# Routed experts: order of scatter-adds and row gathers on GpSimd, and timing of the last expert's output stage on VectorE

A Trainium2 kernel in raw Bass, reviewed for correctness before it was run.

## The reference

~~~python
import numpy as np
import jax
import jax.numpy as jnp
def _softmax(x, axis=-1):
    return jax.nn.softmax(x, axis=axis)
def _gelu(x):
    return jax.nn.gelu(x, approximate=True)
def _silu(x):
    return jax.nn.silu(x)
def _sigmoid(x):
    return jax.nn.sigmoid(x)
def _layernorm(x, axis=-1, eps=1e-05):
    m = jnp.mean(x, axis=axis, keepdims=True)
    v = jnp.var(x, axis=axis, keepdims=True)
    return (x - m) / jnp.sqrt(v + eps)
def _scatter_add(tgt, idx, src, axis=0):
    return tgt.at[idx].add(src)
def _segment_sum(src, seg, n):
    return jax.ops.segment_sum(src, seg, n)
kernel_name = 'mk_gnn_ffn_d1_gnn_r32_7790d2'
def setup_inputs(seed: int=0):
    np.random.seed(seed)
    _w = jnp.asarray
    def _rec_inputs():
        import jax
        import jax.numpy as jnp
        _gk = jax.random.key(seed)
        x = -0.000202 + 1 * jax.random.normal(jax.random.fold_in(_gk, 1), (3125, 256), jnp.float32)
        src = jax.random.randint(jax.random.fold_in(_gk, 2), (50000,), 0, 3125, jnp.int32)
        dst = jax.random.randint(jax.random.fold_in(_gk, 3), (50000,), 0, 3125, jnp.int32)
        _o = jnp.argsort(dst, stable=True)
        src = src[_o]
        dst = dst[_o]
        edge_attr_4 = 0.00121237 + 1.00026 * jax.random.normal(jax.random.fold_in(_gk, 12), (50000, 4), jnp.float32)
        edge_attr_8 = jax.random.uniform(jax.random.fold_in(_gk, 13), (50000, 8), jnp.float32, 0.0, 1)
        node_vec1 = jax.random.uniform(jax.random.fold_in(_gk, 14), (3125, 1), jnp.float32, 0.0, 1)
        return (x, src, dst, edge_attr_4, edge_attr_8, node_vec1)
    x, src, dst, edge_attr_4, edge_attr_8, node_vec1 = _rec_inputs()
    def _L0_gnn_setup():
        import jax, jax.numpy as jnp
        import numpy as np
        N = 25000
        E = 12500
        MUL = 64
        NB = 8
        RN = 64
        NUM_NEIGH = 16.0
        INV_SQRT3 = 1.0 / np.sqrt(3.0)
        def _forward(node_input, node_attr, edge_attr, edge_length_embedded, W_sc0, W_sc1, W_lin1_0, W_lin1_1, fc_w0, fc_w1, W_lin2_0, W_lin2_1, edge_src, edge_dst):
            Nn = node_input.shape[0]
            z = node_attr
            x0 = node_input[:, :MUL]
            x1 = node_input[:, MUL:].reshape(Nn, MUL, 3)
            inv_m = 1.0 / np.sqrt(MUL)
            s0 = x0 @ W_sc0 * z * inv_m
            s1 = jnp.einsum('nuc,uv->nvc', x1, W_sc1) * z[:, :, None] * inv_m
            h0 = x0 @ W_lin1_0 * z * inv_m
            h1 = jnp.einsum('nuc,uv->nvc', x1, W_lin1_1) * z[:, :, None] * inv_m
            hid = jax.nn.silu(edge_length_embedded @ fc_w0 / np.sqrt(NB))
            w = hid @ fc_w1 / np.sqrt(RN)
            wA, wB, wC, wD = (w[:, :MUL], w[:, MUL:2 * MUL], w[:, 2 * MUL:3 * MUL], w[:, 3 * MUL:])
            xs0 = h0[edge_src]
            xs1 = h1[edge_src]
            sh0 = edge_attr[:, :1]
            sh1 = edge_attr[:, 1:4]
            midA = wA * xs0 * sh0
            midD = wD * jnp.einsum('euc,ec->eu', xs1, sh1) * INV_SQRT3
            midB = (wB * xs0)[:, :, None] * sh1[:, None, :]
            midC = wC[:, :, None] * xs1 * sh0[:, None, :]
            mid0 = jnp.concatenate([midA, midD], axis=1)
            mid1 = jnp.concatenate([midB, midC], axis=1)
            inv_nb = 1.0 / np.sqrt(NUM_NEIGH)
            y0 = jax.ops.segment_sum(mid0, edge_dst, num_segments=Nn) * inv_nb
            y1 = jax.ops.segment_sum(mid1.reshape(mid1.shape[0], -1), edge_dst, num_segments=Nn).reshape(Nn, 2 * MUL, 3) * inv_nb
            inv_2m = 1.0 / np.sqrt(2 * MUL)
            o0 = y0 @ W_lin2_0 * z * inv_2m
            o1 = jnp.einsum('nuc,uv->nvc', y1, W_lin2_1) * z[:, :, None] * inv_2m
            c_s = np.float32(np.sin(np.pi / 8.0))
            c_x = np.float32(np.cos(np.pi / 8.0))
            out0 = c_s * s0 + c_x * o0
            out1 = c_s * s1 + c_x * o1
            return jnp.concatenate([out0, out1.reshape(Nn, 3 * MUL)], axis=1)
        key = jax.random.key(seed)
        ks = jax.random.split(key, 14)
        f32 = jnp.float32
        return {'node_input': jax.random.normal(ks[0], (N, 4 * MUL), f32), 'node_attr': jnp.ones((N, 1), f32), 'edge_src': jax.random.randint(ks[1], (E,), 0, N, dtype=jnp.int32), 'edge_dst': jax.random.randint(ks[2], (E,), 0, N, dtype=jnp.int32), 'edge_attr': jax.random.normal(ks[3], (E, 4), f32), 'edge_length_embedded': jax.random.uniform(ks[4], (E, NB), f32), 'W_sc0': jax.random.normal(ks[5], (MUL, MUL), f32), 'W_sc1': jax.random.normal(ks[6], (MUL, MUL), f32), 'W_lin1_0': jax.random.normal(ks[7], (MUL, MUL), f32), 'W_lin1_1': jax.random.normal(ks[8], (MUL, MUL), f32), 'fc_w0': jax.random.normal(ks[9], (NB, RN), f32), 'fc_w1': jax.random.normal(ks[10], (RN, 4 * MUL), f32), 'W_lin2_0': jax.random.normal(ks[11], (2 * MUL, MUL), f32), 'W_lin2_1': jax.random.normal(ks[12], (2 * MUL, MUL), f32)}
    _L0_gnn_all = _L0_gnn_setup()
    _L0_gnn_in = {k: v for k, v in _L0_gnn_all.items() if k in ('W_sc0', 'W_sc1', 'W_lin1_0', 'W_lin1_1', 'fc_w0', 'fc_w1', 'W_lin2_0', 'W_lin2_1')}
    del _L0_gnn_all
    def _L0_ffn_setup():
        import jax, jax.numpy as jnp
        import numpy as np
        B, S, D, F, E, K = (8, 64, 256, 1024, 8, 2)
        key = jax.random.key(seed)
        ks = jax.random.split(key, 10)
        s = 0.02
        return {'x': jax.random.normal(ks[0], (B, S, D), dtype=jnp.float32), 'Wr': jax.random.normal(ks[1], (D, E), dtype=jnp.float32) * s, 'W1s': jax.random.normal(ks[2], (D, F), dtype=jnp.float32) * s, 'b1s': jnp.zeros((F,), dtype=jnp.float32), 'W2s': jax.random.normal(ks[3], (F, D), dtype=jnp.float32) * s, 'b2s': jnp.zeros((D,), dtype=jnp.float32), 'W1p': jax.random.normal(ks[4], (E, D, F), dtype=jnp.float32) * s, 'b1p': jnp.zeros((E, F), dtype=jnp.float32), 'W2p': jax.random.normal(ks[5], (E, F, D), dtype=jnp.float32) * s, 'b2p': jnp.zeros((E, D), dtype=jnp.float32)}
    _L0_ffn_all = _L0_ffn_setup()
    _L0_ffn_in = {k: v for k, v in _L0_ffn_all.items() if k in ('Wr', 'W1s', 'b1s', 'W2s', 'b2s', 'W1p', 'b1p', 'W2p', 'b2p')}
    del _L0_ffn_all
    return {'x': x, 'src': src, 'dst': dst, 'edge_attr_4': edge_attr_4, 'edge_attr_8': edge_attr_8, 'node_vec1': node_vec1, 'L0_gnn_W_sc0': _L0_gnn_in['W_sc0'], 'L0_gnn_W_sc1': _L0_gnn_in['W_sc1'], 'L0_gnn_W_lin1_0': _L0_gnn_in['W_lin1_0'], 'L0_gnn_W_lin1_1': _L0_gnn_in['W_lin1_1'], 'L0_gnn_fc_w0': _L0_gnn_in['fc_w0'], 'L0_gnn_fc_w1': _L0_gnn_in['fc_w1'], 'L0_gnn_W_lin2_0': _L0_gnn_in['W_lin2_0'], 'L0_gnn_W_lin2_1': _L0_gnn_in['W_lin2_1'], 'L0_ffn_Wr': _L0_ffn_in['Wr'], 'L0_ffn_W1s': _L0_ffn_in['W1s'], 'L0_ffn_b1s': _L0_ffn_in['b1s'], 'L0_ffn_W2s': _L0_ffn_in['W2s'], 'L0_ffn_b2s': _L0_ffn_in['b2s'], 'L0_ffn_W1p': _L0_ffn_in['W1p'], 'L0_ffn_b1p': _L0_ffn_in['b1p'], 'L0_ffn_W2p': _L0_ffn_in['W2p'], 'L0_ffn_b2p': _L0_ffn_in['b2p']}
def reference(x, src, dst, edge_attr_4, edge_attr_8, node_vec1, L0_gnn_W_sc0, L0_gnn_W_sc1, L0_gnn_W_lin1_0, L0_gnn_W_lin1_1, L0_gnn_fc_w0, L0_gnn_fc_w1, L0_gnn_W_lin2_0, L0_gnn_W_lin2_1, L0_ffn_Wr, L0_ffn_W1s, L0_ffn_b1s, L0_ffn_W2s, L0_ffn_b2s, L0_ffn_W1p, L0_ffn_b1p, L0_ffn_W2p, L0_ffn_b2p):
    import jax
    import jax.numpy as jnp
    def _L0_gnn_ref(node_input, node_attr, edge_src, edge_dst, edge_attr, edge_length_embedded, W_sc0, W_sc1, W_lin1_0, W_lin1_1, fc_w0, fc_w1, W_lin2_0, W_lin2_1):
        import jax, jax.numpy as jnp
        import numpy as np
        N = 25000
        E = 12500
        MUL = 64
        NB = 8
        RN = 64
        NUM_NEIGH = 16.0
        INV_SQRT3 = 1.0 / np.sqrt(3.0)
        def _forward(node_input, node_attr, edge_attr, edge_length_embedded, W_sc0, W_sc1, W_lin1_0, W_lin1_1, fc_w0, fc_w1, W_lin2_0, W_lin2_1, edge_src, edge_dst):
            Nn = node_input.shape[0]
            z = node_attr
            x0 = node_input[:, :MUL]
            x1 = node_input[:, MUL:].reshape(Nn, MUL, 3)
            inv_m = 1.0 / np.sqrt(MUL)
            s0 = x0 @ W_sc0 * z * inv_m
            s1 = jnp.einsum('nuc,uv->nvc', x1, W_sc1) * z[:, :, None] * inv_m
            h0 = x0 @ W_lin1_0 * z * inv_m
            h1 = jnp.einsum('nuc,uv->nvc', x1, W_lin1_1) * z[:, :, None] * inv_m
            hid = jax.nn.silu(edge_length_embedded @ fc_w0 / np.sqrt(NB))
            w = hid @ fc_w1 / np.sqrt(RN)
            wA, wB, wC, wD = (w[:, :MUL], w[:, MUL:2 * MUL], w[:, 2 * MUL:3 * MUL], w[:, 3 * MUL:])
            xs0 = h0[edge_src]
            xs1 = h1[edge_src]
            sh0 = edge_attr[:, :1]
            sh1 = edge_attr[:, 1:4]
            midA = wA * xs0 * sh0
            midD = wD * jnp.einsum('euc,ec->eu', xs1, sh1) * INV_SQRT3
            midB = (wB * xs0)[:, :, None] * sh1[:, None, :]
            midC = wC[:, :, None] * xs1 * sh0[:, None, :]
            mid0 = jnp.concatenate([midA, midD], axis=1)
            mid1 = jnp.concatenate([midB, midC], axis=1)
            inv_nb = 1.0 / np.sqrt(NUM_NEIGH)
            y0 = jax.ops.segment_sum(mid0, edge_dst, num_segments=Nn) * inv_nb
            y1 = jax.ops.segment_sum(mid1.reshape(mid1.shape[0], -1), edge_dst, num_segments=Nn).reshape(Nn, 2 * MUL, 3) * inv_nb
            inv_2m = 1.0 / np.sqrt(2 * MUL)
            o0 = y0 @ W_lin2_0 * z * inv_2m
            o1 = jnp.einsum('nuc,uv->nvc', y1, W_lin2_1) * z[:, :, None] * inv_2m
            c_s = np.float32(np.sin(np.pi / 8.0))
            c_x = np.float32(np.cos(np.pi / 8.0))
            out0 = c_s * s0 + c_x * o0
            out1 = c_s * s1 + c_x * o1
            return jnp.concatenate([out0, out1.reshape(Nn, 3 * MUL)], axis=1)
        return _forward(node_input, node_attr, edge_attr, edge_length_embedded, W_sc0, W_sc1, W_lin1_0, W_lin1_1, fc_w0, fc_w1, W_lin2_0, W_lin2_1, edge_src, edge_dst)
    def _L0_ffn_ref(x, Wr, W1s, b1s, W2s, b2s, W1p, b1p, W2p, b2p):
        import jax, jax.numpy as jnp
        import numpy as np
        B, S, D, F, E, K = (8, 64, 256, 1024, 8, 2)
        gelu = lambda t: jax.nn.gelu(t, approximate=False)
        shared = gelu(x @ W1s + b1s) @ W2s + b2s
        rw = jax.nn.softmax(x @ Wr, axis=-1)
        topw, topi = jax.lax.top_k(rw, K)
        topw = topw / jnp.sum(topw, axis=-1, keepdims=True)
        mask = jnp.sum(jax.nn.one_hot(topi, E, dtype=topw.dtype) * topw[..., None], axis=-2)
        h = gelu(jnp.einsum('bsd,edf->bsef', x, W1p) + b1p)
        priv = jnp.einsum('bsef,efd->bsed', h, W2p) + b2p
        routed = jnp.einsum('bsed,bse->bsd', priv, mask)
        return shared + routed
    x = x + _L0_gnn_ref(_layernorm(x, axis=-1), node_vec1, src, dst, edge_attr_4, edge_attr_8, L0_gnn_W_sc0, L0_gnn_W_sc1, L0_gnn_W_lin1_0, L0_gnn_W_lin1_1, L0_gnn_fc_w0, L0_gnn_fc_w1, L0_gnn_W_lin2_0, L0_gnn_W_lin2_1)
    x = x + _L0_ffn_ref(_layernorm(x, axis=-1)[None], L0_ffn_Wr, L0_ffn_W1s, L0_ffn_b1s, L0_ffn_W2s, L0_ffn_b2s, L0_ffn_W1p, L0_ffn_b1p, L0_ffn_W2p, L0_ffn_b2p)[0]
    return x
_drawn_inputs = setup_inputs
def setup_inputs(seed=0):
    import zlib
    import numpy as np
    out = dict(_drawn_inputs(seed))
    spreads = {'L0_ffn_b1s': (0.0, 0.1),
     'L0_ffn_b2s': (0.0, 0.1),
     'L0_ffn_b1p': (0.0, 0.337),
     'L0_ffn_b2p': (0.0, 0.1)}
    factors = {}
    for name, (base, spread) in spreads.items():
        noise = np.random.default_rng([zlib.crc32(name.encode()), seed]).standard_normal(out[name].shape)
        drawn = base * np.exp(spread * noise) if base else spread * noise
        out[name] = jnp.asarray(drawn.astype(out[name].dtype))
    for name, factor in factors.items():
        out[name] = (out[name] * factor).astype(out[name].dtype)
    return out
~~~

## The kernel before

This version passed the check below.

Parts that the change does not touch are left out, as marked.

~~~python
from contextlib import ExitStack
import numpy as np
import concourse.bass as bass
from concourse import mybir
ALU = mybir.AluOpType
ACT = mybir.ActivationFunctionType
F32 = mybir.dt.float32
F32R = mybir.dt.float32r
I32 = mybir.dt.int32
AX_X = mybir.AxisListType.X
P = 128
NODES, FEAT, EDGES = 3125, 256, 50000
MUL, NB, RN, NUM_NEIGH = 64, 8, 64, 16.0
HID, EXPERTS = 1024, 8
EPS = 1e-5
NT = -(-NODES // P)
NPAD = NT * P
GROUP = 5
NG = NT // GROUP
C = 4
STEP = C * P
T = -(-EDGES // STEP)
EPAD = T * STEP
HALF = P // 2
TOK = 256
SUB = TOK // P
LEAST = 3
TILES = 2 * NPAD // TOK + 2 + LEAST * (EXPERTS - 2)
PIECES = 8
PLACES = (TILES + 2) * SUB
SLOTS = P * PLACES
KC = FEAT // P
FC = HID // P
SH = GROUP * P
SHH = SH // 2
WW = KC * HID + FC * FEAT
assert NG * GROUP == NT and T % 2 == 0
C_S = float(np.float32(np.sin(np.pi / 8.0)))
C_X = float(np.float32(np.cos(np.pi / 8.0)))
INV_M = 1.0 / float(np.sqrt(MUL))
OUT_SCALE = C_X / float(np.sqrt(2 * MUL)) / float(np.sqrt(NUM_NEIGH))
# ... lines 42 to 44 left out
def gnn_moe_kernel(nc, x, src_t, dst_t, dst_w, sh_t, ele_t, z_t, w_sc0, w_sc1, w_l0, w_l1, fc0, fc1, w_20, w_21,
                   w_r, w1, b1, w2, b2, out):
    def dram(name, shape, dt=F32):
        return nc.dram_tensor(name, shape, dt, kind="Internal").ap()
# ... lines 49 to 55 left out
    with ExitStack() as whole:
        def keep(name, shape, dt=F32):
            return whole.enter_context(nc.sbuf_tensor(name, shape, dt))
# ... lines 59 to 68 left out
        wlo0 = keep("x_wlo0", [P, WW], F32R)
        b1_sb = keep("x_b1", [P, EXPERTS + 1, FC])
        cols_hi = keep("cols_hi", [P, KC, SH], F32R)
        cols_lo = keep("cols_lo", [P, KC, SH], F32R)
        w_in, whi_done, wlo_done = (whole.enter_context(nc.semaphore(n)) for n in ("w_in", "whi_done", "wlo_done"))
        with ExitStack() as graph:
            def gkeep(name, shape, dt=F32):
                return graph.enter_context(nc.sbuf_tensor(name, shape, dt))
# ... lines 77 to 79 left out
            with ExitStack() as edges:
                def ekeep(name, shape, dt=F32):
                    return edges.enter_context(nc.sbuf_tensor(name, shape, dt))
# ... lines 83 to 95 left out
def chain_of(eng, sem):
    done = [0]
    def link(ins):
        done[0] += 1
        ins.then_inc(sem, 1)
        eng.wait_ge(sem, done[0])
    return link
def node_block(nc, v):
# ... lines 104 to 111 left out
    EW = NB * EPAD // P
    assert EW <= WW and NG % 2 == 1
    with ExitStack() as ctx:
        def sb(name, shape, dt=F32):
            return ctx.enter_context(nc.sbuf_tensor(name, shape, dt))
        def pb(name):
            return ctx.enter_context(nc.psum_tensor(name, [P, 512], F32))
        def sem(name):
            return ctx.enter_context(nc.semaphore(name))
# ... lines 121 to 229 left out
        def _(dve):
            link = chain_of(dve, dve_step)
            def normalize(g, tile):
                dve.wait_ge(x_ready, g + 1)
                dve.sem_inc(passed, 1)
                for j in range(GROUP):
                    ins = nc.vector.bn_stats(stats[:, j, :], x_sb[:, at(tile + j), :].rearrange("p o f -> p (o f)"))
                ins.then_inc(stats_done, 1)
                dve.wait_ge(stats_done, g + 1)
# ... lines 239 to 245 left out
                for j in range(GROUP):
                    dve.wait_ge(turned, g * GROUP + j + 1)
                    row = x_sb[:, at(tile + j), :].rearrange("p o f -> p (o f)")
                    nc.vector.tensor_scalar(xn[:, j, 0:MUL], row[:, 0:MUL], mv[:, j, 0:1], rstd[:, j:j + 1],
                                            ALU.subtract, ALU.mult)
# ... lines 251 to 262 left out
            nc.vector.tensor_reduce(span[:, 1:2], dst_f[:], AX_X, ALU.max).then_inc(span_done, 1)
            with dve.Fori(0, NG - 1) as h:
                normalize(h + 1, (h + 1) * GROUP)
            dve.wait_ge(tab_in, 48)
# ... lines 267 to 282 left out
        def _(act):
# ... lines 284 to 287 left out
            for pair in range(2):
                for half, (lin, own) in enumerate([(w_l0, w_sc0), (w_l1, w_sc1)] if pair == 0
                                                  else [(w_l1, w_sc1)] * 2):
                    rows = slice(MUL * half, MUL * half + MUL)
                    act.dma_start(wpair[rows, pair, MUL * half:MUL * half + MUL], lin).then_inc(w_in, 16)
# ... lines 293 to 310 left out
            def group(h, q, more):
                g = h * 2 + q
                for j in range(GROUP):
# ... lines 314 to 317 left out
                    copy_rows(g, q, j)
                    if j == 1 and more:
                        square_root(g + 1)
                first = act.snap(g * GROUP) if more else g * GROUP
                act.wait_ge(h_ready, (g + 1) * GROUP)
                act.dma_start(h_tab.rearrange("(t p) f -> p t f", p=P)[:, at(first, GROUP), :],
                              x_sb[:, at(first, GROUP), :]).then_inc(h_out, 16)
            square_root(0)
            act.wait_ge(zscaled, 1)
            act.sem_inc(xT_ready, 2)
            act.sem_inc(s_ready, 2)
            copy_columns(0, 0, 0)
            with act.Fori(0, NG // 2) as h:
                for q in range(2):
                    group(h, q, True)
# ... lines 333 to 335 left out
        def _(pe):
# ... lines 337 to 363 left out
            turn(0, 0, 0)
            with pe.Fori(0, NG // 2) as h:
                for q in range(2):
                    group(h * 2 + q, q, True)
            group(NG - 1, 0, False)
def edge_block(nc, v):
# ... lines 370 to 373 left out
    with ExitStack() as ctx:
        def sb(name, shape, dt=F32):
            return ctx.enter_context(nc.sbuf_tensor(name, shape, dt))
        def pb(name):
            return ctx.enter_context(nc.psum_tensor(name, [P, 512], F32))
        def sem(name):
            return ctx.enter_context(nc.semaphore(name))
# ... lines 381 to 411 left out
        def _(sp):
# ... lines 413 to 416 left out
            R = sp.value_load(rounds_i[0:1, 0:1], min_val=1, max_val=NPAD // P)
            with sp.Fori(0, R) as r:
                with sp.Fori(0, T // 2) as k:
                    for p in range(2):
                        t = k * 2 + p
# ... lines 422 to 431 left out
        def _(pool):
# ... lines 433 to 437 left out
            R = pool.value_load(rounds_i[0:1, 0:1], min_val=1, max_val=NPAD // P)
            with pool.Fori(0, R) as r:
                with pool.Fori(0, T // 2) as k:
                    for p in range(2):
                        t = k * 2 + p
# ... lines 443 to 456 left out
        def _(act):
            R = act.value_load(rounds_i[0:1, 0:1], min_val=1, max_val=NPAD // P)
# ... lines 459 to 473 left out
            act.sem_inc(hots_done, 2)
            with act.Fori(0, R) as r:
                silu(r, 0, 0)
                silu(r, 1, 1)
                scale_hot(r, 0, 0)
                with act.Fori(0, T // 2 - 1) as k:
                    for p in range(2):
                        silu(r, k * 2 + p + 2, p)
# ... lines 482 to 484 left out
        def _(dve):
# ... lines 486 to 491 left out
            R = dve.value_load(rounds_i[0:1, 0:1], min_val=1, max_val=NPAD // P)
# ... lines 493 to 519 left out
            def add_y(r, j, p):
# ... lines 521 to 523 left out
                dve.wait_ge(y_done, r * T + j + 2)
                for lo, tile in ((0, low_tile), (HALF, high_tile)):
                    acc = y_sb[lo:lo + HALF, at(tile), :, :].rearrange("p o a u -> p (o a u)")
                    ins = nc.vector.tensor_tensor(acc, acc, psY[p][lo:lo + HALF, :], ALU.add)
                ins.then_inc(y_done, 1)
            with dve.Fori(0, R) as r:
                base = setup_links + r * 12
                n = [0]
# ... lines 532 to 559 left out
                products(r, 0, 1, 1)
                with dve.Fori(0, T // 2 - 2) as k:
                    for q in range(2):
                        t = k * 2 + 1 + q
# ... lines 564 to 578 left out
        def _(pe):
            R = pe.value_load(rounds_i[0:1, 0:1], min_val=1, max_val=NPAD // P)
# ... lines 581 to 595 left out
            def segment(r, j, p):
# ... lines 597 to 608 left out
                ins.then_inc(seg_done, 1)
            with pe.Fori(0, R) as r:
                hidden(r, 0, 0, 0)
                hidden(r, 0, 1, 1)
                radial(r, 0, 0)
                with pe.Fori(0, T // 2 - 1) as k:
                    for p in range(2):
                        t = k * 2 + p
# ... lines 617 to 622 left out
def update_block(nc, v):
# ... lines 624 to 626 left out
    WP = WW // (NG - 1)
    assert NG % 2 == 1 and WP * (NG - 1) == WW
    with ExitStack() as ctx:
        def sb(name, shape, dt=F32):
            return ctx.enter_context(nc.sbuf_tensor(name, shape, dt))
        def pb(name):
            return ctx.enter_context(nc.psum_tensor(name, [P, 512], F32))
        def sem(name):
            return ctx.enter_context(nc.semaphore(name))
# ... lines 636 to 670 left out
        def _(sp):
# ... lines 672 to 683 left out
            for g in range(NG):
                sp.wait_ge(x_in[g], 16)
                sp.sem_inc(x_ready, 1)
            def store_rows(g, first):
                sp.wait_ge(xn_done, (g + 1) * GROUP)
                for src, dst in ((x_sb[:, at(first, GROUP), :], xnew_d), (xn[:], xn_d)):
                    sp.dma_start(dst[0:NPAD, :].rearrange("(t p) f -> p t f", p=P)[:, at(first, GROUP), :], src
                                 ).then_inc(rows_out, 16)
                sp.wait_ge(rows_out, 32 * (g + 1))
# ... lines 693 to 699 left out
            store_rows(0, 0)
            with sp.Fori(0, NG // 2) as h:
                for q in range(2):
                    first = sp.snap((h * 2 + q + 1) * GROUP)
                    first_col = sp.snap((h * 2 + q) * SH)
                    store_cols(h * 2 + q, q, first_col)
                    store_rows(h * 2 + q + 1, first)
            sp.wait_ge(b1_in, 16)
        @block.gpsimd
        def _(pool):
            with pool.Fori(0, NG) as g:
                for j in range(GROUP):
                    pool.wait_ge(turned, g * GROUP + j + 1)
# ... lines 713 to 715 left out
        def _(dve):
# ... lines 717 to 744 left out
            def normalize(g, first_group):
# ... lines 746 to 753 left out
                dve.wait_ge(rows_free, g + 1)
                if not first_group:
                    dve.wait_ge(x_turned, g * GROUP)
                for j in range(GROUP):
                    nc.vector.tensor_scalar(xn[:, j, :], x_sb[:, at(g * GROUP + j), :].rearrange("p o f -> p (o f)"),
                                            mv[:, j, 0:1], rstd[:, j:j + 1], ALU.subtract, ALU.mult
                                            ).then_inc(xn_done, 1)
                if not first_group:
                    dve.wait_ge(whi_part, g)
                    part = at((g - 1) * WP, WP)
# ... lines 764 to 769 left out
            def first_stage(g, q, columns):
# ... lines 771 to 777 left out
                statistics(g, GROUP - 1)
                normalize(g, not columns)
            first_stage(0, 0, False)
            with dve.Fori(0, NG // 2) as h:
                for q in range(2):
                    first_stage(h * 2 + q + 1, 1 - q, True)
# ... lines 784 to 788 left out
        def _(act):
# ... lines 790 to 826 left out
            act.sem_inc(whi_done, 1)
            with act.Fori(0, NG // 2) as h:
                for q in range(2):
                    b = h * 2 + q
# ... lines 831 to 849 left out
        def _(pe):
# ... lines 851 to 861 left out
            def mix(g, q, j):
# ... lines 863 to 865 left out
                for c in range(4):
                    o = MUL * (c + 1) if c < 3 else 0
                    ins = nc.tensor.matmul(psO[i][:, o:o + MUL], yT[:, i, P * c:P * c + P], w2[:, c, :],
                                           start=True, stop=True)
# ... lines 870 to 903 left out
            for j in range(GROUP):
# ... lines 905 to 908 left out
                mix(0, 0, j)
            with pe.Fori(0, NG // 2) as h:
                for q in range(2):
                    b = h * 2 + q
# ... lines 913 to 922 left out
def route_steps(nc, v, sb, dve, link, psR, psT):
    logits, pos_i, meta_i, counts_i = v["logits"], v["pos_i"], v["meta_i"], v["counts_i"]
    E = EXPERTS
    TALL = [P, NT, E]
# ... lines 927 to 950 left out
    DOUBLINGS = (NT - 1).bit_length()
# ... lines 952 to 963 left out
    def best_value(k):
        values = rest if k else gate
        link(nc.vector.tensor_reduce(best[k][:], values[:], AX_X, ALU.max))
        link(nc.vector.tensor_tensor(same[:], values[:], wide(best[k][:]), ALU.is_equal))
# ... lines 968 to 1034 left out
def load_w2(eng, raw, w2, e, sem):
    eng.dma_start(raw[:, KC * HID:].rearrange("p (k f) -> p k f", k=FC),
                  w2[at(e)].rearrange("o (k p) f -> p (o k) f", p=P)).then_inc(sem, 16)
def expert_blocks(nc, v):
    with ExitStack() as ctx:
        def sb(name, shape, dt=F32):
            return ctx.enter_context(nc.sbuf_tensor(name, shape, dt))
# ... lines 1042 to 1045 left out
        slot_index = sb("x_slot_index", [P, SUB], I32)
        meta_all = sb("x_meta_all", [P, TILES + 2, SUB, 2], I32)
        o_out, rows_in, index_set, gather_go, w1_in, w2_in = (ctx.enter_context(nc.semaphore(n)) for n in (
            "o_out", "rows_in", "index_set", "gather_go", "w1_in", "w2_in"))
# ... lines 1050 to 1062 left out
def down_product(nc, ps, hhi, hlo, whi, wlo, f):
    for n, (h, w) in enumerate(((hhi, whi), (hhi, wlo), (hlo, whi))):
        ins = nc.tensor.matmul(ps, h, w2_part(w, f), start=(f == 0 and n == 0), stop=(f == FC - 1 and n == 2))
    return ins
def shared_block(nc, v):
# ... lines 1068 to 1070 left out
    with ExitStack() as ctx:
        def sb(name, shape, dt=F32):
            return ctx.enter_context(nc.sbuf_tensor(name, shape, dt))
        def pb(name):
            return ctx.enter_context(nc.psum_tensor(name, [P, 512], F32))
        def sem(name):
            return ctx.enter_context(nc.semaphore(name))
        xhi, xlo = v["cols_hi"], v["cols_lo"]
        xnew = sb("s_xnew", [P, GROUP, FEAT])
        hf = [sb(f"s_hf{i}", [P, SHH]) for i in range(4)]
        hhi = sb("s_hhi", [P, FC, SH], F32R)
        hlo = sb("s_hlo", [P, FC, SH], F32R)
        biased = sb("s_biased", [P, 2, FEAT])
        ob = sb("s_ob", [P, GROUP, FEAT])
        TALL = [P, NT, EXPERTS]
# ... lines 1086 to 1107 left out
        WP = WW // (NG - 1)
        UP = 2 * FC
        @block.sync
        def _(sp):
            def load_xnew(tile):
                sp.dma_start(xnew[:], xnew_d.rearrange("(t p) f -> p t f", p=P)[:, at(tile, GROUP), :]
                             ).then_inc(xnew_in, 16)
            def store(tile):
                sp.dma_start(out[0:NPAD, :].rearrange("(t p) f -> p t f", p=P)[:, at(tile, GROUP), :], ob[:]
                             ).then_inc(o_out, 16)
            def load_columns(h, col):
# ... lines 1119 to 1132 left out
            sp.sem_inc(ob_free, 1)
            with sp.Fori(1, NG - 1) as h:
                col = sp.snap(h * SH)
                tile = sp.snap(h * GROUP)
                before = sp.snap((h - 1) * GROUP)
                load_columns(h, col)
                sp.wait_ge(ob_done, (h + 1) * GROUP + 1)
                store(before)
                load_xnew(tile)
                sp.wait_ge(o_out, (h + 1) * 16)
                sp.sem_inc(ob_free, 1)
# ... lines 1144 to 1149 left out
        def _(pool):
# ... lines 1151 to 1153 left out
            def turn_of(n):
                points = [(up_done, i, 0) for i in range(1, UP, 2)] + [(up_done, UP, 0)] * 2
                points += [(down_done, 0, j) for j in (1, 2, 2, 3, 4)]
                g, (what, i, j) = 1 + n // len(points), points[n % len(points)]
                pool.wait_ge(what, g * UP + i if j == 0 else g * GROUP + j + GROUP)
            pool.wait_ge(placed, 1)
            for t in range(NT):
                g = t // GROUP
                if t % GROUP == 0 and g > 1:
                    pool.wait_ge(sent[g % 2], 32 * GROUP * (g // 2))
                for k in range(2):
# ... lines 1165 to 1176 left out
        def _(act):
# ... lines 1178 to 1182 left out
            def hidden(g):
# ... lines 1184 to 1197 left out
                high(UP - 1)
            with act.Fori(0, NG - 1) as h:
                hidden(h)
                act.wait_ge(w_in, 64)
# ... lines 1202 to 1207 left out
        def _(dve):
# ... lines 1209 to 1217 left out
            def rows_ready(g):
# ... lines 1219 to 1221 left out
                dve.wait_ge(ob_free, g + 1)
            def output(g, j):
                t = g * GROUP + j
                dve.wait_ge(down_done, t + 1 + GROUP)
# ... lines 1226 to 1250 left out
            for j in range(GROUP):
# ... lines 1252 to 1262 left out
                if j == 4:
                    slots()
                output(0, j)
            place()
            with dve.Fori(0, NG - 1) as h:
                g = h + 1
                for i in range(UP):
                    low(g, i)
                rows_ready(g)
                output(g, 0)
                dve.wait_ge(whi_part, h + 1)
                part = at(h * WP, WP)
                nc.vector.tensor_tensor(wlo[1][:, part], raw[:, part], whi[1][:, part].bitcast(F32), ALU.subtract
                                        ).then_inc(wlo_part, 1)
                for j in range(1, GROUP):
                    output(g, j)
            dve.wait_ge(wlo_part, NG - 1)
            dve.sem_inc(wlo_done, 1)
        @block.tensor
        def _(pe):
            pe.sem_inc(down_done, GROUP)
            def up(g, i):
                f, half = i // 2, i % 2
                pe.wait_ge(gelu_done, g * UP + i + 1)
                up_product(nc, psA[i % 4][:, 0:SHH], whi[0], wlo[0],
                           lambda k, half=half: xhi[:, k, SHH * half:SHH * half + SHH],
                           lambda k, half=half: xlo[:, k, SHH * half:SHH * half + SHH], f).then_inc(up_done, 1)
            def down(g, j):
                t = g * GROUP + j
                pe.wait_ge(ob_done, t + 1 if j == 0 else t)
                for f in range(FC):
                    if j == 0:
                        pe.wait_ge(hlo_done, g * UP + 2 * f + 2 + 4)
# ... lines 1296 to 1306 left out
            for j in range(GROUP):
                down(0, j)
            with pe.Fori(0, NG - 1) as h:
                g = h + 1
                pe.wait_ge(xT_in, 32 * g)
# ... lines 1312 to 1326 left out
def routed_block(nc, v):
# ... lines 1328 to 1330 left out
    with ExitStack() as ctx:
        def sb(name, shape, dt=F32):
            return ctx.enter_context(nc.sbuf_tensor(name, shape, dt))
        def pb(name):
            return ctx.enter_context(nc.psum_tensor(name, [P, 512], F32))
        def sem(name):
            return ctx.enter_context(nc.semaphore(name))
        index = [sb(f"q_index{m}", [P, 1], I32) for m in range(SUB)]
        xhi = sb("q_xhi", [P, 2, KC, TOK], F32R)
        xlo = sb("q_xlo", [P, 2, KC, TOK], F32R)
        hf = [sb(f"q_hf{i}", [P, TOK]) for i in range(FC)]
        hhi = sb("q_hhi", [P, FC, TOK], F32R)
        hlo = sb("q_hlo", [P, FC, TOK], F32R)
        biased = sb("q_biased", [P, SUB, FEAT])
        ob = [sb(f"q_ob{m}", [P, FEAT]) for m in range(SUB)]
        psA = [pb(f"q_psA{i}") for i in range(4)]
        psB = ctx.enter_context(nc.psum_tensor("q_psB", [P, 2, 512 // FEAT, FEAT], F32))
        psX = pb("q_psX")
        rows_in, w1_in, w2_in = v["rows_in"], v["w1_in"], v["w2_in"]
        added, add_go, ob_free = sem("q_added"), sem("q_add_go"), sem("q_ob_free")
        begun, turned, split_go = sem("q_begun"), sem("q_turned"), sem("q_split_go")
        xhi_done, xlo_done = sem("q_xhi_done"), sem("q_xlo_done")
        w1_hi, w1_lo, w2_hi, w2_lo = sem("q_w1_hi"), sem("q_w1_lo"), sem("q_w2_hi"), sem("q_w2_lo")
        up_done, gelu_done, hhi_done, hlo_done = sem("q_up_done"), sem("q_gelu_done"), sem("q_hhi_done"), sem("q_hlo_done")
        down_done, biased_done, ob_done = sem("q_down_done"), sem("q_biased_done"), sem("q_ob_done")
        block = ctx.enter_context(nc.Block())
        HALF_W = PIECES // 2
        def within(value, most=TILES - 1):
            return nc.s_assert_within(value, 0, most, skip_runtime_bounds_check_because=
                                      "the experts' tiles add up to TILES at most")
        def extent(eng, e):
            n = eng.value_load(counts_i[0:1, e:e + 1], min_val=LEAST, max_val=TILES)
            first = eng.value_load(counts_i[0:1, EXPERTS + e:EXPERTS + e + 1], min_val=LEAST * e, max_val=TILES - LEAST)
            return n, first
        def further(eng, n, first, tile):
            with eng.Fori(2, n) as i:
                tile(within(first + i))
        def piece(w, part, n):
            width = WW // PIECES
            return w[:, (part * HALF_W + n) * width:(part * HALF_W + n + 1) * width]
        @block.sync
        def _(sp):
            for e in range(3, EXPERTS + 1):
                sp.wait_ge(w1_lo, (e - 2) * HALF_W)
                load_w1(sp, raw, w1, e, w1_in)
                sp.wait_ge(w2_lo, (e - 2) * HALF_W)
                load_w2(sp, raw, w2, e, w2_in)
        @block.gpsimd
        def _(pool):
            pool.sem_inc(ob_free, 3 * SUB)
            def add(d, m):
                pool.wait_ge(ob_done, d * SUB + m + 1 + 2 * SUB)
                pool.sem_inc(add_go, 1)
                pool.indirect_dma_start(
                    out=out, out_offset=bass.IndirectOffsetOnAxis(ap=index[m][:], axis=0),
                    in_=ob[m][:], in_offset=None, compute_op=ALU.add).then_inc(added, 16)
            def landed(d, m):
                pool.wait_ge(added, (d * SUB + m + 1) * 16)
                pool.sem_inc(ob_free, 1)
            def rows_of(s):
                pool.wait_ge(turned, s)
                gather_rows(nc, pool, v, s)
            all_but_two = pool.value_load(counts_i[0:1, 2 * EXPERTS:2 * EXPERTS + 1], min_val=LEAST * EXPERTS - 2,
                                          max_val=TILES - 2)
            for s in range(1, 4):
                rows_of(s)
            rows_of(4)
            pool.wait_ge(v["o_out"], 16 * NG)
            add(0, 0)
            landed(0, 0)
            add(0, 1)
            with pool.Fori(1, all_but_two) as d:
                rows_of(within(d + 4, TILES + 1))
                landed(d - 1, 1)
                add(d, 0)
                landed(d, 0)
                add(d, 1)
            for d in range(2):
                landed(all_but_two + (d - 1), 1)
                add(all_but_two + d, 0)
                landed(all_but_two + d, 0)
                add(all_but_two + d, 1)
            landed(all_but_two + 1, 1)
            pool.wait_ge(rows_in, (all_but_two + 4) * SUB * 16)
        @block.scalar
        def _(act):
            act.sem_inc(gelu_done, 4)
            def columns(s):
                side = act.snap(s % 2)
                act.wait_ge(turned, s + 1)
                act.wait_ge(xlo_done, s + 1)
                nc.scalar.activation(xhi[:, at(side), :, :].rearrange("p o k n -> p (o k n)"), psX[:, 0:KC * TOK], ACT.Copy
                                     ).then_inc(xhi_done, 1)
            def tile(s, e, after=None):
                for f in range(FC):
                    act.wait_ge(up_done, s * FC + f + 1)
                    act.wait_ge(hlo_done, s * FC + f + 1)
                    nc.scalar.activation(hf[f][:], psA[f % 4][:, 0:TOK], ACT.Gelu, bias=b1_sb[:, e + 1, f:f + 1]
                                         ).then_inc(gelu_done, 1)
                    if f == 1:
                        columns(s + 1)
                    if after is not None and f < HALF_W:
                        after(f)
            columns(0)
            for e in range(EXPERTS):
                n, first = extent(act, e)
                def split_w2(i, e=e, first=first):
                    if i == 0:
                        act.wait_ge(down_done, first + 1)
                        act.wait_ge(w2_in, 16 * e)
                    nc.scalar.activation(piece(whi[(e + 1) % 2], 1, i), piece(raw, 1, i), ACT.Copy).then_inc(w2_hi, 1)
                def split_w1(i, e=e):
                    if i == 0:
                        act.wait_ge(w1_in, 16 * (e + 1))
                    nc.scalar.activation(piece(whi[e % 2], 0, i), piece(raw, 0, i), ACT.Copy).then_inc(w1_hi, 1)
                tile(first, e, split_w2 if e > 0 else None)
                tile(within(first + 1), e, split_w1 if e + 1 < EXPERTS else None)
                act.sem_inc(begun, 1)
                further(act, n, first, lambda s, e=e: tile(s, e))
        @block.vector
        def _(dve):
            dve.sem_inc(hlo_done, FC)
            dve.sem_inc(ob_done, 2 * SUB)
            dve.sem_inc(biased_done, 2 * SUB)
            dve.sem_inc(xlo_done, 1)
            def split_x(s):
                side = dve.snap(s % 2)
                dve.wait_ge(xhi_done, s + 1)
                nc.vector.tensor_tensor(xlo[:, at(side), :, :].rearrange("p o k n -> p (o k n)"), psX[:, 0:KC * TOK],
                                        xhi[:, at(side), :, :].rearrange("p o k n -> p (o k n)").bitcast(F32),
                                        ALU.subtract).then_inc(xlo_done, 1)
            def high(s, f):
                dve.wait_ge(gelu_done, s * FC + f + 1 + 4)
                nc.vector.tensor_copy(hhi[:, f, :], hf[f][:]).then_inc(hhi_done, 1)
            def low(s, f):
                dve.wait_ge(hhi_done, s * FC + f + 1)
                nc.vector.tensor_tensor(hlo[:, f, :], hf[f][:], hhi[:, f, :].bitcast(F32), ALU.subtract
                                        ).then_inc(hlo_done, 1)
            def output(s, e):
                side = dve.snap(s % 2)
                done = within(s - 2)
                dve.wait_ge(ob_free, s * SUB + SUB)
                dve.wait_ge(down_done, s + 1)
                for m in range(SUB):
                    nc.vector.tensor_copy(index[m][:], meta_all[:, at(done), m, 0:1].rearrange("p o c -> p (o c)"))
                    nc.vector.tensor_tensor(biased[:, m, :], psB[:, at(side), m, :].rearrange("p o f -> p (o f)"),
                                            b2_sb[:, e + 1, :], ALU.add).then_inc(biased_done, 1)
                for m in range(SUB):
                    dve.wait_ge(biased_done, s * SUB + m + 1)
                    nc.vector.tensor_scalar(ob[m][:], biased[:, m, :],
                                            meta_all[:, at(done), m, 1:2].rearrange("p o c -> p (o c)").bitcast(F32),
                                            None, ALU.mult).then_inc(ob_done, 1)
            def tile(s, e, done=None, after=None):
                high(s, 0)
                for f in range(FC):
                    if f + 1 < FC:
                        high(s, f + 1)
                    low(s, f)
                    if f == 0 and done is not None:
                        output(*done)
                    if f == 2:
                        split_x(s + 1)
                    if after is not None and f < HALF_W:
                        after(f)
            split_x(0)
            for e in range(EXPERTS):
                n, first = extent(dve, e)
                def split_w2(i, e=e):
                    dve.wait_ge(w2_hi, (e - 1) * HALF_W + i + 1)
                    w = (e + 1) % 2
                    nc.vector.tensor_tensor(piece(wlo[w], 1, i), piece(raw, 1, i), piece(whi[w], 1, i).bitcast(F32),
                                            ALU.subtract).then_inc(w2_lo, 1)
                def split_w1(i, e=e):
                    dve.wait_ge(w1_hi, e * HALF_W + i + 1)
                    w = e % 2
                    nc.vector.tensor_tensor(piece(wlo[w], 0, i), piece(raw, 0, i), piece(whi[w], 0, i).bitcast(F32),
                                            ALU.subtract).then_inc(w1_lo, 1)
                tile(first, e, (first, e - 1) if e > 0 else None, split_w2 if e > 0 else None)
                tile(within(first + 1), e, (within(first + 1), e - 1) if e > 0 else None,
                     split_w1 if e + 1 < EXPERTS else None)
                dve.sem_inc(begun, 1)
                further(dve, n, first, lambda s, e=e: tile(s, e, (s, e)))
            output(first + n, EXPERTS - 1)
            output(first + n + 1, EXPERTS - 1)
        @block.tensor
        def _(pe):
            def turn(s):
                pe.wait_ge(rows_in, (s + 1) * SUB * 16)
                pe.wait_ge(xlo_done, s + 1)
                for k in range(KC):
                    for m in range(SUB):
                        ins = nc.tensor.transpose(psX[:, TOK * k + P * m:TOK * k + P * m + P],
                                                  rows[:, m, P * k:P * k + P],
                                                  ident[:])
                ins.then_inc(turned, 1)
            def down(s, e, f, side, fresh=False):
                h = e % 2
                if fresh and f % 2 == 0:
                    pe.wait_ge(w2_lo, (e - 1) * HALF_W + f // 2 + 1)
                    pe.sem_inc(begun, 1)
                pe.wait_ge(hlo_done, s * FC + f + 1 + FC)
                if f == 0:
                    pe.wait_ge(ob_done, s * SUB + SUB)
                for m in range(SUB):
                    for k, (a, w) in enumerate(((hhi, whi[1 - h]), (hhi, wlo[1 - h]), (hlo, whi[1 - h]))):
                        ins = nc.tensor.matmul(psB[:, at(side), m, :].rearrange("p o f -> p (o f)"),
                                               a[:, f, P * m:P * m + P], w2_part(w, f),
                                               start=(f == 0 and m == 0 and k == 0), stop=(f == FC - 1 and k == 2),
                                               skip_group_check=True)
                if f == FC - 1:
                    ins.then_inc(down_done, 1)
            def tile(s, e, done=None, fresh=False, apart=False):
                h = e % 2
                side = pe.snap(s % 2)
                if done is not None:
                    done_side = pe.snap(done[0] % 2)
                if apart:
                    for f in range(FC):
                        down(*done, f, done_side)
                for f in range(FC):
                    if done is not None and not apart:
                        down(*done, f, done_side, fresh)
                    if f == 0:
                        pe.wait_ge(xlo_done, s + 2)
                    pe.wait_ge(gelu_done, s * FC + f + 1)
                    up_product(nc, psA[f % 4][:, 0:TOK], whi[1 - h], wlo[1 - h],
                               lambda k: xhi[:, at(side), k, :].rearrange("p o n -> p (o n)"),
                               lambda k: xlo[:, at(side), k, :].rearrange("p o n -> p (o n)"), f).then_inc(up_done, 1)
                    if f == 1:
                        turn(s + 1)
            pe.sem_inc(down_done, 2)
            turn(0)
            for e in range(EXPERTS):
                n, first = extent(pe, e)
                if e > 0:
                    pe.wait_ge(w1_lo, e * HALF_W)
                    pe.sem_inc(begun, 1)
                tile(first, e, (within(first - 1), e - 1) if e > 0 else None)
                tile(within(first + 1), e, (first, e), e > 0)
                further(pe, n, first, lambda s, e=e: tile(s, e, (within(s - 1), e), apart=e == EXPERTS - 1))
            last = within(first + n - 1)
            side = pe.snap(last % 2)
            for f in range(FC):
                down(last, EXPERTS - 1, f, side)
def kernel(**inputs):
    import concourse.bacc as bacc
    from concourse.bass_utils import run_bass_kernel_spmd
    a = {k: np.asarray(v) for k, v in inputs.items()}
# ... lines 1579 to 1584 left out
    columns = [fc1[:, MUL * k:MUL * (k + 1)] for k in (1, 0, 3, 2)]
    b1 = np.concatenate([a["L0_ffn_b1s"][None], a["L0_ffn_b1p"]]).reshape(EXPERTS + 1, FC, P).transpose(2, 0, 1)
    arrays = {
        "x": rows(a["x"], NPAD),
# ... lines 1589 to 1598 left out
        "fc0": np.tile(a["L0_gnn_fc_w0"], (2, 2)),
        "fc1": np.tile(np.concatenate(columns, axis=1), (2, 1)),
# ... lines 1601 to 1603 left out
        "w1": np.concatenate([a["L0_ffn_W1s"][None], a["L0_ffn_W1p"]]),
        "b1": b1.reshape(P, (EXPERTS + 1) * FC),
        "w2": np.concatenate([a["L0_ffn_W2s"][None], a["L0_ffn_W2p"]]),
        "b2": np.concatenate([a["L0_ffn_b2s"][None], a["L0_ffn_b2p"]]),
# ... lines 1608 to 1610 left out
    for name, m in arrays.items():
        m = np.ascontiguousarray(m)
        given[f"in_{name}"] = m
        args[name] = nc.dram_tensor(f"in_{name}", m.shape, mybir.dt.from_np(m.dtype), kind="ExternalInput").ap()
    args["out"] = nc.dram_tensor("out_rows", (NPAD + P, FEAT), F32, kind="ExternalOutput").ap()
# ... lines 1616 to 1619 left out
~~~

## The change

The change folds the two scatter-adds of a tile into one helper, `adds`, which issues the first add, starts the next row gather while that add is in flight, and then finishes both adds. For the last expert, whose down products already run apart from the up products, VectorE now finishes a tile's output one tile sooner. A `late` output in the expert's second tile makes up the shift, and an `early` output in each later tile keeps it. Only one output is then left after the loop, so the tail of the kernel is shorter.

~~~diff
--- before.py
+++ after.py
@@ -1395,23 +1395,20 @@
             for s in range(1, 4):
                 rows_of(s)
             rows_of(4)
             pool.wait_ge(v["o_out"], 16 * NG)
-            add(0, 0)
-            landed(0, 0)
-            add(0, 1)
-            with pool.Fori(1, all_but_two) as d:
-                rows_of(within(d + 4, TILES + 1))
-                landed(d - 1, 1)
+            def adds(d, gather=None):
                 add(d, 0)
+                if gather is not None:
+                    rows_of(gather)
                 landed(d, 0)
                 add(d, 1)
+                landed(d, 1)
+            adds(0)
+            with pool.Fori(1, all_but_two) as d:
+                adds(d, within(d + 4, TILES + 1))
             for d in range(2):
-                landed(all_but_two + (d - 1), 1)
-                add(all_but_two + d, 0)
-                landed(all_but_two + d, 0)
-                add(all_but_two + d, 1)
-            landed(all_but_two + 1, 1)
+                adds(all_but_two + d)
             pool.wait_ge(rows_in, (all_but_two + 4) * SUB * 16)
         @block.scalar
         def _(act):
             act.sem_inc(gelu_done, 4)
@@ -1479,16 +1476,20 @@
                     dve.wait_ge(biased_done, s * SUB + m + 1)
                     nc.vector.tensor_scalar(ob[m][:], biased[:, m, :],
                                             meta_all[:, at(done), m, 1:2].rearrange("p o c -> p (o c)").bitcast(F32),
                                             None, ALU.mult).then_inc(ob_done, 1)
-            def tile(s, e, done=None, after=None):
+            def tile(s, e, done=None, after=None, early=None, late=None):
                 high(s, 0)
                 for f in range(FC):
                     if f + 1 < FC:
                         high(s, f + 1)
                     low(s, f)
                     if f == 0 and done is not None:
                         output(*done)
+                    if f == 1 and early is not None:
+                        output(*early)
+                    if f == FC - 1 and late is not None:
+                        output(*late)
                     if f == 2:
                         split_x(s + 1)
                     if after is not None and f < HALF_W:
                         after(f)
@@ -1505,13 +1506,14 @@
                     w = e % 2
                     nc.vector.tensor_tensor(piece(wlo[w], 0, i), piece(raw, 0, i), piece(whi[w], 0, i).bitcast(F32),
                                             ALU.subtract).then_inc(w1_lo, 1)
                 tile(first, e, (first, e - 1) if e > 0 else None, split_w2 if e > 0 else None)
+                last = e == EXPERTS - 1
                 tile(within(first + 1), e, (within(first + 1), e - 1) if e > 0 else None,
-                     split_w1 if e + 1 < EXPERTS else None)
+                     None if last else split_w1, late=(within(first + 2), e) if last else None)
                 dve.sem_inc(begun, 1)
-                further(dve, n, first, lambda s, e=e: tile(s, e, (s, e)))
-            output(first + n, EXPERTS - 1)
+                further(dve, n, first, lambda s, e=e, last=last:
+                        tile(s, e, None if last else (s, e), early=(within(s + 1, TILES), e) if last else None))
             output(first + n + 1, EXPERTS - 1)
         @block.tensor
         def _(pe):
             def turn(s):
~~~

## The check

The check is the build for the chip, then a run in the instruction-level simulator with its race detector on. The run must end, and the outputs must be finite and agree with the reference within bounds. The ways it can end:

A. it passes
B. a data race: two accesses to the same memory (SBUF, PSUM or DRAM) that nothing orders, a PSUM bank conflict among them
C. a semaphore race: a wait that different increments can meet, or an increment or clear that is not ordered with a wait and can change what the wait sees
D. deadlock or hang: instructions wait on each other for ever, whether the build finds the cycle, the simulator stops, or the run times out
E. NaN or inf turns up in an output or on the way
F. wrong values: finite, but they differ from the reference by more than the check allows
G. a read of memory that was never written or still holds another tile's data, or an access out of bounds
H. the build refuses the kernel: no space, an operand or instruction that the hardware rules do not allow, or a check of the builder such as low-precision accumulation
I. the chip stops the program with an error

## The review, before the run

**Output coverage (VectorE).** `output(s, e)` finishes tile `s - 2`.
- For the last expert, `tile(first)` and `tile(first+1)` still call `output(first)` and `output(first+1)` with `e - 1`, the right bias row for tiles first-2 and first-1.
- `late` calls `output(first+2)`. The loop over s = first+2 .. first+n-1 calls `output(s+1)`, that is first+3 .. first+n. The tail calls `output(first+n+1)`.
- Every index appears once and in order, so dropping `output(first + n, ...)` is right. `LEAST = 3` gives the loop at least one trip.
- `biased_done` starts at 4, so the wait `s*SUB+m+1` still matches, with 2(s-2) increments behind it.

**Can the earlier output wait for ever on `down_done`?**
- `early` needs down(s-1). PE runs `tile(..., apart=True)`, so all eight downs precede up(s,0). They need hlo of tile s-1, which VectorE has finished.
- `late` needs down(first). PE interleaves down(first,f) before up(first+1,f), and VectorE reaches `late` only after low(first+1,7), which follows up(first+1,7). That is satisfied.

**`ob_free` against the gather, the least trusted place.** `rows_of` now sits between `add(d,0)` and `landed(d,0)`, so a blocked gather delays `ob_free`.
- `early` in tile s needs tile s-2 landed (6+2k ≥ 2(s+1)+2 gives k ≥ s-1). `adds(s-2)` contains `rows_of(s+2)`, which waits for turn(s+1), issued in PE tile s after up(s,1).
- That turn needs rows s+1, gathered in `adds(s-3)`, whose output was made in VectorE tile s-2.
- It also needs `xlo_done >= s+2`, that is split_x(s), done in VectorE tile s-1. Up(s,0) and up(s,1) need `gelu_done` 8s+2, which with the initial 4 means gelu(s-1,5).
- None of these needs VectorE past f==1 of tile s, so there is no cycle.
- `late`: `adds(first-1)` waits for turn(first+2) in PE tile first+1 at f==1. Its inputs come from VectorE tile `first`. Safe.
- Earlier experts: output(s) needs `adds(s-3)`, which waits for turn(s) in PE tile s-1. Rows s+1 now also wait for output(s-1), at f==0 of VectorE tile s-1, which needs only up(s-1,0) and up(s-1,1) from PE. Safe.
- Start: `rows_of(4)` needs turn(3) in PE tile 2, and `adds(0)` needs output(2). Output(3) waits for both and neither needs it.

**Counts on GpSimd.** With A = `all_but_two`, adds cover 0, 1..A-1, A and A+1, which is every tile. Gathers after the initial ones run 5..A+3, so the final wait of (A+4)·SUB·16 is met. The last gather waits for `turned` A+3 = total+1, the number of turns PE makes.

**Buffers.** `index[m]` and `ob[m]` are rewritten only after `dve.wait_ge(ob_free, s * SUB + SUB)`, which means both adds of the previous tile landed. Each add lands before the next is issued, so accumulates into `out` stay serial and no two adds share `added` in flight. `rows` is still guarded by `turned`.

**PSUM.** Early output reads psB bank (s-1)%2. The Trainium skill's PSUM page makes a shared bank and quadrant an error, so this matters. PE may meanwhile run down(s) in the other bank. Down(s+1) returns to this bank only after `ob_done >= (s+1)*SUB+SUB`, which requires output of tile s-1.

**Ranges and build.** first+2 ≤ TILES-1, because first ≤ TILES-LEAST. s+1 is asserted up to TILES, and `done` is asserted again. `last=last` is bound in the lambda.

**Numerics.** The same operations run in the same add order per tile. No new memory is read.

Chances: A 0.93, B 0.015, C 0.01, D 0.025, E 0.002, F 0.006, G 0.004, H 0.007, I 0.001.

Forecast: A

## The result

The version passed the check. It also gave the right result on a Trainium2 chip.

## An earlier try

An earlier version of this change deadlocked:

~~~text
DeadlockException: Deadlock detected!
simulate(): machine quiescent with 17 timeline(s) still parked — deadlock:
  core 0 I-14882: parked on DeviceAcquire { device: Engine { engine: PE, component: WAIT_STAGE }, role: OTHER, parts: DeviceParts { mask: 65535, mode: 0 } }
  core 0 I-14882: parked on SemWait { wait: SyncWait { sync_type: semaphore, id: 247, ant_name: Some("q_hlo_done"), wait_mode: sem_ge_reg, wait_value: None, wait_reg: Some("PE_tmp_14879") }, receive_overhead_ns: 29 }
  core 0 I-14883: parked on DeviceAcquire { device: Engine { engine: PE, component: WAIT_STAGE }, role: OTHER, parts: DeviceParts { mask: 65535, mode: 0 } }
  core 0 I-14884: parked on DeviceAcquire { device: Engine { engine: PE, component: WAIT_STAGE }, role: OTHER, parts: DeviceParts { mask: 65535, mode: 0 } }
  core 0 I-14885: parked on DeviceAcquire { device: Engine { engine: PE, component: WAIT_STAGE }, role: OTHER, parts: DeviceParts { mask: 65535, mode: 0 } }
  core 0 I-14886: parked on DeviceAcquire { device: Engine { engine: PE, component: WAIT_STAGE }, role: OTHER, parts: DeviceParts { mask: 65535, mode: 0 } }
[cut]
~~~

From that version to this one:

~~~diff
--- before.py
+++ after.py
@@ -1390,33 +1390,30 @@
             def rows_of(s):
                 pool.wait_ge(turned, s)
                 gather_rows(nc, pool, v, s)
             all_but_two = pool.value_load(counts_i[0:1, 2 * EXPERTS:2 * EXPERTS + 1], min_val=LEAST * EXPERTS - 2,
                                           max_val=TILES - 2)
             for s in range(1, 4):
                 rows_of(s)
             rows_of(4)
             pool.wait_ge(v["o_out"], 16 * NG)
-            add(0, 0)
-            landed(0, 0)
-            add(0, 1)
-            with pool.Fori(1, all_but_two) as d:
-                rows_of(within(d + 4, TILES + 1))
-                landed(d - 1, 1)
+            def adds(d, gather=None):
                 add(d, 0)
+                if gather is not None:
+                    rows_of(gather)
                 landed(d, 0)
                 add(d, 1)
+                landed(d, 1)
+            adds(0)
+            with pool.Fori(1, all_but_two) as d:
+                adds(d, within(d + 4, TILES + 1))
             for d in range(2):
-                landed(all_but_two + (d - 1), 1)
-                add(all_but_two + d, 0)
-                landed(all_but_two + d, 0)
-                add(all_but_two + d, 1)
-            landed(all_but_two + 1, 1)
+                adds(all_but_two + d)
             pool.wait_ge(rows_in, (all_but_two + 4) * SUB * 16)
         @block.scalar
         def _(act):
             act.sem_inc(gelu_done, 4)
             def columns(s):
                 side = act.snap(s % 2)
                 act.wait_ge(turned, s + 1)
                 act.wait_ge(xlo_done, s + 1)
                 nc.scalar.activation(xhi[:, at(side), :, :].rearrange("p o k n -> p (o k n)"), psX[:, 0:KC * TOK], ACT.Copy
~~~

## Which parts matter

Each of these was run through the same check:

- the change without its part at lines 1399 to 1413 (from `add(0, 0)`) of the kernel before: deadlocked ("DeadlockException: Deadlock detected! / simulate(): machine quiescent with 17 timeline(s) still parked — deadlock: /   core 0 I-14882: parked on DeviceAcquire { device: Engine { engine: PE, component: WAIT_STAGE }, role: OTHER, parts: DeviceParts { mask: 65535, mode: 0 } }")
- the change without its part at lines 1491 to 1491 (from `if f == 2:`) of the kernel before: deadlocked ("DeadlockException: Deadlock detected! / simulate(): machine quiescent with 6 timeline(s) still parked — deadlock: /   core 0 I-15039: parked on SemWait { wait: SyncWait { sync_type: semaphore, id: 97, ant_name: Some("barrier_Pool_Activation_PE_DVE_SP_release"), wait_mode: sem_ge_imm, wait_value: Some(1), wait_reg: None }, receive_overhead_ns: 0 }")

## Why

**Where the risk lies.** VectorE's `early` output blocks it inside tile s. Everything it waits for must therefore be reachable without later VectorE work of tile s. In code order VectorE has by then issued low(s,0) and low(s,1). Low(s,2) to low(s,7) and split_x(s+1) come after.

**ob_free, old GpSimd order.** `early` calls output(s+1), which waits `ob_free` ≥ 2(s+1)+2. With 6 from `pool.sem_inc(ob_free, 3 * SUB)`, both adds of tiles 0..s-2 must have landed. In the old loop, trip d = s-1 runs `rows_of(within(d + 4, TILES + 1))` first and `landed(d - 1, 1)`, which is landed(s-2,1), second.
- `rows_of(s+3)` waits for turn(s+2), which PE issues in tile s+1 after up(s+1,1).
- PE tile s+1 is `apart`, so down(s,0..7) comes before those ups.
- Down(s,2) waits for low(s,2), which VectorE issues only after the output it is blocked in.

The ring is VectorE on GpSimd, GpSimd on PE, PE on VectorE.

The earlier try had exactly this order and deadlocked, with PE parked on `q_hlo_done`, which PE waits on only in `down`. The change without its GpSimd part repeats the failure.

**ob_free, new order.** `adds(s-2)` contains `rows_of(s+2)`, which waits for turn(s+1) in PE tile s, one tile earlier. That tile's downs are of s-1, whose lows are complete. Up(s,0) and up(s,1) need gelu(s-1,5), and the turn needs split_x(s), done in VectorE tile s-1. The trailing `landed(d, 1)` in `adds` then no longer sits behind the following gather.

**The ring depends on the data.** By the code, in the last tile of all (s = total-1) the old tail had no gather in front of landed(s-2,1), and the last loop trip's gather needed only turn(s+1). With n = `LEAST` in the last expert, the ring would not close. This is not run.

**`late`.** It stands at f = 7, after low(first+1,7) and split_x(first+2). By the code it would not block even under the old order. This too is not run separately.

**Output coverage.** The calls are first, first+1, `late` first+2, `early` first+3..first+n, tail first+n+1: each once. Without the lines that call `early` and `late`, outputs first+2..first+n are missing, and the adds wait for `ob_done` increments that never come. That run deadlocked; the one line printed of its six parked timelines is a barrier wait, so the place is read from the code.

**Gathers.** The loop gathers 5..A+3, which matches `pool.wait_ge(rows_in, (all_but_two + 4) * SUB * 16)`. The last needs `turned` A+3 = total+1, which is PE's number of turns.

**psB.** Output(s+1) reads side (s-1)%2 while PE may write side s%2. Down(s+1) returns to the first side only after `pe.wait_ge(ob_done, s * SUB + SUB)` at its own s.

**ob, index and out.** Each `add` is followed by its `landed` before the next, and VectorE rewrites `ob[m]` and `index[m]` only after `ob_free`.

**Not settled.** The logs as printed do not name the trip, and each shows only some of the parked timelines. The new GpSimd order with the old VectorE order was not run. Other routings rest on the counts. `gather_rows` is left out above.

## On a chip

The version gave the right result on a Trainium2 chip, which settles that run but not other routings or timings. The Trainium skill's DMA page says an accumulating DMA loses another write that lands between its read and its write. By the code, each `landed` wait keeps the adds to `out` apart.

## The review in hindsight

The forecast was right. The deciding step was the `ob_free` count followed through GpSimd: "`adds(s-2)` contains `rows_of(s+2)`, which waits for turn(s+1), issued in PE tile s after up(s,1)." The review also named this as the least trusted place, and the earlier try's deadlock, which goes away with the GpSimd part, bears that out.

One detail is inexact. "`adds(s-3)`, whose output was made in VectorE tile s-2" fails for s = first+2. There output(s-1) is output(first+1), made at f == 0 of tile first+1, which is s-1. It still comes before the `early` wait in tile s, so the conclusion stands.

The review treated the moved gather only as a possible new delay ("a blocked gather delays `ob_free`"). It did not say that the old order, with `landed(d - 1, 1)` behind `rows_of(within(d + 4, TILES + 1))`, can deadlock with the earlier output. Running the same count on the removed lines would have shown that the VectorE half of the change depends on the GpSimd half.

## What to carry to other kernels

When a wait moves earlier on one engine, list what that engine still has to issue after it, then walk the releasing engine's code backwards from the release: every wait in front of it counts, even one for another job such as a gather. Do the walk with tile numbers, since here a shift of one tile (turn(s+2) against turn(s+1)) decided between a deadlock and a pass. Where calls move from a tail into a loop, list the full index sequence and check that each appears once.
